# A change to a kernel

A Trainium2 kernel in raw Bass for eight cores. Each change is traced through the code before it is run; then its result is given, and at the end why.

## The inputs

From the reference program:

~~~python
kernel_name = 'mk_perceiver_d1_seqx_r4_2c4d3d'
~~~

The reference program's inputs, by name, type and shape, before any split over the cores:

~~~text
x: float32 [32, 64, 256]
ctx_1024: float32 [32, 1601, 256]
fside_1x16xSxS2_0: float32 [1, 16, 64, 1601]
L0_xattn_wq: float32 [256, 16, 16]
L0_xattn_bq: float32 [16, 16]
L0_xattn_wk: float32 [256, 16, 16]
L0_xattn_bk: float32 [16, 16]
L0_xattn_wv: float32 [256, 16, 16]
L0_xattn_bv: float32 [16, 16]
L0_xattn_wo: float32 [16, 16, 256]
L0_xattn_bo: float32 [256]
L0_attn_Wq: float32 [256, 2048]
L0_attn_Wk: float32 [256, 256]
L0_attn_Wv: float32 [256, 256]
L0_attn_Wg: float32 [256, 96]
L0_attn_Wo: float32 [2048, 256]
L0_ffn_W_router: float32 [256, 8]
L0_ffn_b_router: float32 [8]
L0_ffn_W1: float32 [8, 256, 1024]
L0_ffn_b1: float32 [8, 1024]
L0_ffn_W2: float32 [8, 1024, 256]
L0_ffn_b2: float32 [8, 256]
~~~

## The kernel

This version passes the check below. Parts that the changes do not touch are left out, as marked.

~~~python
from contextlib import ExitStack
import numpy as np
import concourse.bass as bass
from concourse import mybir
F32 = mybir.dt.float32
F32R = mybir.dt.float32r
ALU = mybir.AluOpType
ACT = mybir.ActivationFunctionType
AX = mybir.AxisListType
P = 128
NCORES = 8
B_ALL, LQ, D = 32, 64, 256
B = B_ALL // NCORES
S = 1601
TOK = B * LQ
NT = TOK // P
KC = D // P
EPS = 1e-5
LOWEST = -3.0e38
BANK = 512
H, HD = 16, 16
NPAIR = H // 2
QH, NQ = 4, H // 4
PR = 2 * HD
SR = 3 * PR
NU = B * NQ
SP = S + 1
COLS = [(0, 402), (402, 400), (802, 400), (1202, 400)]
HALVES = [(0, 802), (802, S)]
NCOL = len(COLS)
ST = -(-S // P)
LAST = S - (ST - 1) * P
TB = -(-ST // 2)
PIECES = 2 * NCOL
PARTS = [(k, slice(*of)) for of in ((0, HALVES[1][0]), (HALVES[1][0], SP)) for k in range(KC)]
NEAR = {0: [3, 4], 1: [5], 2: [6], 3: [7]}
FAR = {5: [0, 1], 6: [2]}
EXP_AT = {1: (0, 0), 2: (0, 1), 4: (1, 0), 5: (1, 1)}
C_AT = {(0, 3): 0, (0, 6): 1, (1, 0): 2, (1, 1): 3}
PROJECTIONS = [("k", 0, j) for j in range(NCOL)] + [("v", f) for f in range(TB)] + [("k", 1, j) for j in range(NCOL)]
PROJECT_AT = dict(zip([(1, f) for f in range(2, 2 + NCOL)] + [(2, f) for f in range(TB)] + [(3, f) for f in range(NCOL)], PROJECTIONS))
FIRST_AT = {f: [2 * (f - 4), 2 * (f - 4) + 1] for f in range(4, 4 + NCOL)}
FIRST_EXP_AT = {6: [(0, 0), (0, 1)], 9: [(1, 0)], 10: [(1, 1)]}
SECOND_AT = HALVES[1][0] // P // 2
SUMS_AT, FOLD_AT, CT_AT = 1, 3, 5
NH, KV, DH = 32, 4, 64
GH = NH // KV
QC = NH * DH // P
CH = GH // 2
UNITS = NT * KV
RING = 4
HEADS_OUT_AT, NORM_SUMS_AT, NORM_AT = (0, 2), (0, 4), (0, 6)
TURN_NORMED_AT, KEEP_NORMED_AT = (1, 0), (1, 1)
FILL_AT = {(1, 2): (0, 0), (1, 3): (0, 1), (1, 4): (1, 0), (1, 5): (1, 1), (1, 6): (2, 1), (2, 0): (3, 0), (2, 1): (3, 1),
           (2, 2): (4, 0), (2, 3): (4, 1), (3, 5): (5, 0), (3, 6): (5, 1), (NQ, 0): (6, 0), (NQ, 1): (6, 1)}
KEEP_AT = {(1, 4): 0, (1, 6): 1, (2, 0): 2, (2, 2): 3, (2, 4): 4, (NQ, 0): 5, (NQ, 2): 6}
GATES_AT, MASK_AT = (2, 1), (1, 5)
FIRST_SCORES_AT, FIRST_TOPS_AT = {(2, 4): 0, (2, 6): 1, (NQ, 2): 2}, {(2, 6): 0, (3, 1): 1, (NQ, 2): 2}
FIRST_EXPS_AT = {(3, 0): [(0, 0)], (3, 1): [(0, 1)], (3, 3): [(1, 0)], (3, 5): [(1, 1)], (NQ, 2): [(2, 0), (2, 1)]}
FIRST_SCALE_AT = {(3, 4): (0,), (3, 5): (1,)}
FIRST_TURN_AT, FIRST_TURNED_AT = {(NQ, 0): 0, (NQ, 1): 1}, {(NQ, 1): [0, 1]}
FIRST = 2
IN_HALVES = (UNITS - 2, UNITS - 1)
FILL_AFTER = {1: [0, 1], 2: [2, 3, 4], 3: [5, 6]}
PROJECTED = max(FILL_AFTER) + 1
FIRST_SUMS_AT, FIRST_NORM_AT, TURN_FIRST_AT, KEEP_FIRST_AT = KV + 2, KV + 3, KV + 4, KV + 5
HIGH_AT = {2: (0, 1), 6: (1, 0)}
SUM_STEPS = 2
LN = 3
MASKED = -1.0e30
NE, FF = 8, 1024
FC = FF // P
UPB = FC // 2
WHOLE_UPB = 2
class Region:
    def __init__(self, at, end):
        self.at, self.end = at, end
class Phase:
    def __init__(self, sync, gpsimd, tensor, scalar, vector, done=None):
        self.sync, self.gpsimd, self.tensor, self.scalar, self.vector, self.done = sync, gpsimd, tensor, scalar, vector, done or {}
class Shared:
    pass
def rows_of(t):
    return P if t < ST - 1 else LAST
def layer_norm(dve, nc, x_all, stats, mv, std, xn, chain, std_ready):
    for j in range(NT):
# ... lines 87 to 97 left out
def layer_norm_root(pool, nc, std, minus_half, chain, std_ready):
    pool.wait_ge(chain, 2 * NT + 1)
    nc.gpsimd.tensor_tensor(std[:, :], std[:, :], minus_half[:, :], ALU.pow).then_inc(std_ready, 1)
def cross_attention(nc, dram, sb, bank, sem, keep):
# ... lines 102 to 107 left out
    raw_c = sb(Region(low_at, early.end), "raw_c", [P, KC, SP])
    wk, wv = pair(early, "wk", [P, KC, D]), pair(early, "wv", [P, KC, D])
    raw_wk, raw_wv = sb(early, "raw_wk", [P, KC, D]), sb(early, "raw_wv", [P, KC, D])
    keep.when_projected = Region(keep.early_again.at, early.at)
    KT = pair(early, "KT", [P, SP])
    keep.when_stacked, keep.always = Region(keep.when_projected.end, early.at), Region(early.at, early.end)
    bias = sb(scored, "bias", [P, NPAIR, S])
    stack = sb(scored, "stack", [P, 2, 2, SP], F32R)
    V = [sb(late, f"V{r}", [P, ST, D]) for r in range(2)]
    probs = [sb(late, f"probs{r}", [P, 2, S]) for r in range(2)]
    PT = [sb(late, f"PT{r}", [P, 2, QH * LQ]) for r in range(2)]
    queries = sb(late, "queries", [P, NPAIR, TOK])
    QS = [sb(late, f"QS{r}", [P, 2, 2, LQ], F32R) for r in range(2)]
# ... lines 121 to 124 left out
    bk, bv, bq = sb(late, "bk", [P, KC]), sb(late, "bv", [P, 2]), sb(late, "bq", [P, KC])
    top = [sb(late, f"top{r}", [P, 2, NCOL]) for r in range(2)]
    neg_max = [sb(late, f"neg_max{r}", [P, 2]) for r in range(2)]
    total = [sb(late, f"total{r}", [P, 2, 2]) for r in range(2)]
    inverse = [sb(late, f"inverse{r}", [P, 2]) for r in range(2)]
    stats, mv, std = sb(late, "q_stats", [P, NT, 6]), sb(late, "q_mv", [P, NT, 2]), sb(late, "q_std", [P, NT])
    wq, rows_q = sb(keep.starting, "wq", [P, KC, D]), sb(keep.starting, "rows_q", [P, KC, TOK])
    xn, xnT = sb(keep.starting, "q_xn", [P, NT, D]), sb(keep.starting, "q_xnT", [P, KC, TOK])
    score_bank, turn_bank, proj_bank, out_bank = bank[0:2], bank[2:4], bank[4:6], bank[6:8]
    wk_loaded, wv_loaded, x_loaded, wq_loaded = sem("wk_loaded"), sem("wv_loaded"), sem("x_loaded"), sem("wq_loaded")
    ident_loaded, bk_loaded, q_loaded, bo_loaded = sem("ident_loaded"), sem("bk_loaded"), sem("q_loaded"), sem("bo_loaded")
    late_loaded, bias_loaded = sem("late_loaded"), [sem(f"bias_loaded{a}") for a in range(NQ)]
# ... lines 137 to 139 left out
    q_stacked = [sem(f"q_stacked{a}") for a in range(2)]
    c_loaded, c_high, c_ready = [sem(f"c_loaded{i}") for i in range(2 * KC)], sem("c_high"), sem("c_ready")
    qs_high, raw_ready, qs_ready = sem("qs_high"), sem("raw_ready"), sem("qs_ready")
    p_filled, k_high, p_kept = sem("c_projected"), sem("k_high"), sem("c_projection_kept")
    stacked = [[sem(f"stacked{r}_{i}") for i in range(2)] for r in range(2)]
# ... lines 145 to 152 left out
    ONE, TWO = 1, 2
    STACK_PARTS = 3
    FULL = 16 * STACK_PARTS
    def turn_of(b, a, f):
        n = (b * NQ + a) * TB + f
        return n % 2, n // 2
    def k_before(b, c, j):
        return (b * KC + c) * NCOL + j
    def before_projection(b, event):
        return b * len(PROJECTIONS) + PROJECTIONS.index(event)
    def projected(b, event):
        return before_projection(b, event) + 1
    def bank_of(b, event):
        return proj_bank[before_projection(b, event) % 2]
    def before_group(a, f):
        return (a, f - 1) if f else (a - 1, TB - 1)
    def after(b, a):
        return (b, a + 1) if a + 1 < NQ else (b + 1, 0)
    def unit(b, a):
        return b * NQ + a
    def tiles_of(f):
        return range(2 * f, min(2 * f + 2, ST))
    def sync(sp, meanwhile):
        chunked = lambda ap: ap.rearrange("(k p) n -> p k n", p=P)
        def load_context(b):
            if b:
                sp.wait_ge(p_filled, len(PROJECTIONS) * b)
            for i, (k, cols) in enumerate(PARTS):
                sp.dma_start(raw_c[:, k, cols], dram["ctxT"][b, k, :, cols]).then_inc(c_loaded[i], 16)
        def stack_keys(u, i):
            b, a = u // NQ, u % NQ
            sp.wait_ge(p_kept, projected(b, ("k", a // 2, NCOL - 1)))
            if u >= 2:
                sp.wait_ge(s_read, PIECES * (u - 2) + NCOL * (i + 1) + TWO)
            rows = slice((2 * (a % 2) + i) * PR, (2 * (a % 2) + i + 1) * PR)
            for n, part in enumerate((KT[0], KT[0], KT[1])):
                sp.dma_start(stack[n * PR:(n + 1) * PR, u % 2, i, :].bitcast(F32),
                             part[rows, :].bitcast(F32)).then_inc(stacked[u % 2][i], 16)
        def load_bias(a):
            sp.dma_start(bias[:, 2 * a:2 * a + 2, :], dram["bias"][2 * a:2 * a + 2].rearrange("r p s -> p r s")).then_inc(bias_loaded[a], 16)
        def spread_queries(a):
            sp.wait_ge(q_kept, KC)
            for p in range(2 * a, 2 * a + 2):
                for n in range(STACK_PARTS):
                    sp.dma_start(queries[n * PR:(n + 1) * PR, p::NPAIR // KC, :], rows_q[p * PR:(p + 1) * PR, :, :]).then_inc(q_stacked[a], 16)
        sp.dma_start(x_all[:, :, :], dram["x"].rearrange("(t p) d -> p t d", p=P)).then_inc(x_loaded, 16)
        sp.dma_start(ident[:, :], dram["ident"]).then_inc(ident_loaded, 16)
        sp.dma_start(raw_wk[:, :, :], chunked(dram["wk"])).then_inc(wk_loaded, 16)
        load_context(0)
        sp.dma_start(raw_wv[:, :, :], chunked(dram["wv"])).then_inc(wv_loaded, 16)
        load_bias(0)
        load_bias(1)
        sp.dma_start(bo_x[:, :], dram["bo_x"]).then_inc(bo_loaded, 16)
        sp.dma_start(bv[:, :], dram["bv"]).then_inc(late_loaded, 16)
        sp.dma_start(fold[:, :, :], dram["fold"]).then_inc(late_loaded, 16)
        for a in range(2):
            spread_queries(a)
        for u in range(2):
            for i in range(2):
                stack_keys(u, i)
        load_bias(2)
        for u in range(2, NU):
            if u % NQ == 2 and u // NQ + 1 < B:
                load_context(u // NQ + 1)
            for i in range(2):
                stack_keys(u, i)
            if u == 2:
                load_bias(3)
            meanwhile(sp, u)
    def gpsimd(pool):
        def context_low(b, i):
            if b and i == 0:
                pool.wait_ge(qs_ready, 2 * unit(b, 0))
            k, cols = PARTS[i]
            pool.wait_ge(c_high, 2 * KC * b + i + 1)
            nc.gpsimd.tensor_tensor(cT[1][:, k, cols], raw_c[:, k, cols], cT[0][:, k, cols].bitcast(F32),
                                    ALU.subtract).then_inc(c_ready, 1)
        def stack_queries(b, a):
            r, u = a % 2, unit(b, a)
            low = slice(PR, 2 * PR)
            q = lambda rows, i: queries[rows, 2 * a + i:2 * a + i + 1, b * LQ:(b + 1) * LQ].to_broadcast([rows.stop - rows.start, 2, LQ])
            if u >= 2:
                pool.wait_ge(s_filled, PIECES * (u - 1))
            if b == 0:
                pool.wait_ge(q_stacked[a % 2], FULL * 2)
            pool.wait_ge(c_ready, 2 * KC * (b + 1))
            if u:
                pool.wait_ge(qs_ready, 2 * u)
            for i in range(2):
                nc.gpsimd.tensor_tensor(QS[r][0:SR, i, :, :], q(slice(0, SR), i), pairmask[0:SR, :, :], ALU.mult).then_inc(qs_high, 1)
            pool.wait_ge(qs_high, 2 * u + 2)
            for i in range(2):
                nc.gpsimd.tensor_tensor(raw_q[low, i, :, :], q(low, i), pairmask[low, :, :], ALU.mult).then_inc(raw_ready, 1)
            pool.wait_ge(raw_ready, 2 * u + 2)
            for i in range(2):
                nc.gpsimd.tensor_tensor(QS[r][low, i, :, :], raw_q[low, i, :, :], QS[r][low, i, :, :].bitcast(F32),
                                        ALU.subtract).then_inc(qs_ready, 1)
        nc.gpsimd.memset(keep.minus_half[:, :], -0.5).then_inc(half_ready, 1)
        pool.wait_ge(half_ready, 1)
        layer_norm_root(pool, nc, std, keep.minus_half, chain, std_ready)
        pool.wait_ge(c_ready, 2 * KC - 1)
        context_low(0, 2 * KC - 1)
        pool.wait_ge(q_loaded, 2 * 16)
        stack_queries(0, 0)
        stack_queries(0, 1)
        pool.wait_ge(normed, 1)
        pool.wait_ge(qs_ready, 4)
        pool.wait_ge(bo_loaded, 16)
        nc.gpsimd.tensor_tensor(x_all[:, :, :], x_all[:, :, :],
                                bo_x[:, :].rearrange("p (a n) -> p a n", a=1).to_broadcast([P, NT, D]), ALU.add).then_inc(keep.bo_added, 1)
        for b in range(B):
            stack_queries(b, 2)
            stack_queries(b, 3)
            if b + 1 < B:
                for i in range(2 * KC):
                    context_low(b + 1, i)
            if b + 1 < B:
                stack_queries(b + 1, 0)
                stack_queries(b + 1, 1)
    def tensor(pe, meanwhile):
        def three(to, left, right):
            todo = [(k, x, y) for k in range(KC) for x, y in ((0, 0), (0, 1), (1, 0))]
            for i, (k, x, y) in enumerate(todo):
                last = nc.tensor.matmul(to, left(k, x), right(k, y), start=(i == 0), stop=(i == len(todo) - 1))
            return last
        def project(b, event):
            n = before_projection(b, event)
            if event in (PROJECTIONS[0], PROJECTIONS[NCOL // 2]):
                pe.wait_ge(c_ready, 2 * KC * b + KC * (1 + PROJECTIONS.index(event) // 2))
            if n >= 2:
                pe.wait_ge(p_kept, n - 1)
            to = bank_of(b, event)
            if event[0] == "k":
                c, (at, n) = event[1], COLS[event[2]]
                last = three(to[:, 0:n], lambda k, x: wk[x][:, k, c * P:(c + 1) * P], lambda k, y: cT[y][:, k, at:at + n])
            else:
                for t in tiles_of(event[1]):
                    n = rows_of(t)
# ... lines 291 to 293 left out
        def project_queries(c):
            for k in range(KC):
                last = nc.tensor.matmul(turn_bank[c][:, 0:TOK], wq[:, k, c * P:(c + 1) * P], xnT[:, k, :], start=(k == 0), stop=(k == KC - 1))
            last.then_inc(q_filled, 1)
        def piece(b, a, m):
            u = unit(b, a)
            i, (at, n) = m // NCOL, COLS[m % NCOL]
            if m == 0:
                pe.wait_ge(qs_ready, 2 * u + 2)
            if m % NCOL == 0:
                pe.wait_ge(stacked[u % 2][i], FULL * (u // 2 + 1))
            pe.wait_ge(s_read, PIECES * u + m - 1 + TWO)
            nc.tensor.matmul(score_bank[m % 2][:, 0:n], QS[u % 2][0:SR, i, :, :], stack[0:SR, u % 2, i, at:at + n],
                             start=True, stop=True).then_inc(s_filled, 1)
        def turn(b, a, f):
            u = unit(b, a)
            r, before = turn_of(b, a, f)
            if f == 0:
# ... lines 312 to 321 left out
        def weigh(b, a, f):
            r, before = turn_of(b, a, f)
            if a == 0:
                pe.wait_ge(p_kept, projected(b, ("v", f)))
            if f == 0:
                u = unit(b, a)
                pe.wait_ge(scaled, u - 1 + TWO)
                if a % 2:
# ... lines 330 to 338 left out
        def fold_heads(b, a):
            pe.wait_ge(out_read, unit(b, a) + 1)
            for h in range(QH):
                last = nc.tensor.matmul(out_bank[a % 2][(h % 2) * LQ:(h % 2 + 1) * LQ, D + (h // 2) * HD:D + (h // 2 + 1) * HD],
                                        raw_out[a % 2][:, h % 2, :], fold[:, h, :], start=True, stop=True)
            last.then_inc(folded, 1)
        def turn_heads(b):
            pe.wait_ge(scaled, NQ * (b + 1) + TWO)
            nc.tensor.transpose(out_bank[1][:, 384:512], by_query[:, :, :], ident[:, :]).then_inc(ct_turned, 1)
        def step(b, a):
            u = unit(b, a)
            for f in range(TB):
                for m in NEAR.get(f, []) if u + 1 < NU else []:
                    piece(*after(b, a), m)
                for m in FAR.get(f, []) if u + 2 < NU else []:
# ... lines 354 to 377 left out
        last.then_inc(xT_filled, 1)
        pe.wait_ge(wq_loaded, 16)
        pe.wait_ge(xT_kept, 1)
        project_queries(0)
# ... lines 382 to 405 left out
    def keep_turned(eng, copy, b, a, f):
        r, before = turn_of(b, a, f)
        n, m = rows_of(2 * f), len(tiles_of(f))
        eng.wait_ge(t_filled[r], before + 1)
        if before:
            eng.wait_ge(t_used[r], before)
        copy(PT[r][0:n, 0:m, :], turn_bank[r][0:n, 0:m * D].rearrange("p (t c) -> p t c", t=m)).then_inc(t_kept[r], 1)
    def scalar(act, meanwhile):
        def context_high(b, i):
            k, cols = PARTS[i]
            act.wait_ge(c_loaded[i], 16 * (b + 1))
            nc.scalar.copy(cT[0][:, k, cols], raw_c[:, k, cols]).then_inc(c_high, 1)
        def keep_k(b, c, j):
            at, n = COLS[j]
            if j == 0:
                for r in range(2):
                    for i in range(2):
                        if b or c:
                            act.wait_ge(stacked[r][i], FULL * (KC * b + c))
            act.wait_ge(p_filled, projected(b, ("k", c, j)))
            nc.scalar.activation(KT[0][:, at:at + n], bank_of(b, ("k", c, j))[:, 0:n], ACT.Identity,
                                 bias=bk[:, c:c + 1]).then_inc(k_high, 1)
        def keep_queries(c):
            act.wait_ge(q_filled, c + 1)
            nc.scalar.activation(rows_q[:, c, :], turn_bank[c][:, 0:TOK], ACT.Identity,
                                 bias=bq[:, c:c + 1], scale=float(HD) ** -0.5).then_inc(q_kept, 1)
        def exponentials(b, a, i, half):
            u, r = unit(b, a), a % 2
            at, to = HALVES[half]
            act.wait_ge(max_ready, 2 * u + i + 1)
            if i == 0 and half == 0:
                act.wait_ge(sums_taken, u - 1 + TWO)
            nc.scalar.activation(probs[r][:, i, at:to], probs[r][:, i, at:to], ACT.Exp, bias=neg_max[r][:, i:i + 1],
                                 accum_out=total[r][:, i, half:half + 1]).then_inc(exp_done, 1)
        def keep_product(b, a):
            u = unit(b, a)
            r, before = turn_of(b, a, TB - 1)
            act.wait_ge(t_used[r], before + 1)
            act.wait_ge(folded, u - 1 + TWO)
            nc.scalar.copy(raw_out[a % 2][:, :, :], out_bank[a % 2][:, 0:2 * LQ].rearrange("p (h q) -> p h q", h=2))\
                .then_inc(out_read, 1)
# ... lines 447 to 464 left out
        act.sem_inc(folded, TWO)
        act.dma_start(wq[:, :, :], dram["wq"].rearrange("(k p) n -> p k n", p=P)).then_inc(wq_loaded, 16)
        act.dma_start(bk[:, :], dram["bk"]).then_inc(bk_loaded, 16)
        act.dma_start(bq[:, :], dram["bq"]).then_inc(q_loaded, 16)
# ... lines 469 to 490 left out
    def vector(dve, meanwhile):
        def keep_k(b, c, j):
            at, n = COLS[j]
            dve.wait_ge(k_high, k_before(b, c, j) + 1)
            nc.vector.scalar_tensor_tensor(KT[1][:, at:at + n], bank_of(b, ("k", c, j))[:, 0:n], bk[:, c:c + 1],
                                           KT[0][:, at:at + n].bitcast(F32), ALU.add, ALU.subtract).then_inc(p_kept, 1)
        def keep_v(b, f):
            dve.wait_ge(p_filled, projected(b, ("v", f)))
            n, m = rows_of(2 * f), len(tiles_of(f))
            nc.vector.tensor_copy(V[b % 2][0:n, 2 * f:2 * f + m, :],
                                  bank_of(b, ("v", f))[0:n, 0:m * D].rearrange("p (t c) -> p t c", t=m)).then_inc(p_kept, 1)
        def keep_projected(b, event):
            if event[0] == "k":
                keep_k(b, *event[1:])
            else:
                keep_v(b, *event[1:])
        def logits(b, a, m):
# ... lines 508 to 517 left out
            nc.vector.tensor_tensor_reduce(probs[r][:, i, at:at + n], score_bank[m % 2][:, 0:n],
                                           bias[:, 2 * a + i, at:at + n], 1.0, LOWEST,
                                           ALU.add, ALU.max, top[r][:, i, j:j + 1]).then_inc(s_read, 1)
            if j == NCOL - 1:
                dve.wait_ge(s_read, PIECES * u + m + 1 + TWO)
                nc.vector.tensor_reduce(neg_max[r][:, i:i + 1], top[r][:, i, :], AX.X, ALU.max,
                                        negate=True).then_inc(max_ready, 1)
        def invert_sums(b, a):
            u, r = unit(b, a), a % 2
            dve.wait_ge(exp_done, 4 * u + 4)
            dve.wait_ge(scaled, u - 1 + TWO)
            nc.vector.tensor_tensor(inverse[r][:, :], total[r][:, :, 0], total[r][:, :, 1], ALU.add).then_inc(sums_taken, 1)
            dve.wait_ge(sums_taken, u + 1 + TWO)
            nc.vector.reciprocal(inverse[r][:, :], inverse[r][:, :]).then_inc(sums_step, 1)
        def scale_heads(b, a):
            u, r = unit(b, a), a % 2
            dve.wait_ge(folded, u + 1 + TWO)
            dve.wait_ge(sums_step, u + 1)
            if a == 0 and b:
                dve.wait_ge(ct_turned, b)
            nc.vector.tensor_tensor(by_query[:, 2 * a:2 * a + 2, :], out_bank[r][:, D:D + 2 * HD].rearrange("p (i d) -> p i d", i=2),
                                    inverse[r][:, :].rearrange("p (i x) -> p i x", x=1).to_broadcast([P, 2, HD]),
                                    ALU.mult).then_inc(scaled, 1)
        def keep_heads(b):
            dve.wait_ge(ct_turned, b + 1)
            nc.vector.tensor_tensor(heads[:, :, b * LQ:(b + 1) * LQ], out_bank[1][:, 384:512].rearrange("p (h q) -> p h q", h=2),
                                    bv[:, :].rearrange("p (h x) -> p h x", x=1).to_broadcast([P, 2, LQ]), ALU.add).then_inc(ct_ready, 1)
        def step(b, a):
            u = unit(b, a)
            for f in range(TB):
                if f + 1 < TB and f % 2 == 0:
                    keep_turned(dve, nc.vector.tensor_copy, b, a, f + 1)
                for m in NEAR.get(f, []) if u + 1 < NU else []:
                    logits(*after(b, a), m)
                for m in FAR.get(f, []) if u + 2 < NU else []:
                    logits(*after(*after(b, a)), m)
                if f == SUMS_AT:
                    invert_sums(b, a)
                if f == FOLD_AT + 1 and u:
                    scale_heads((u - 1) // NQ, (u - 1) % NQ)
                if f == CT_AT + 1 and u and a == 0:
                    keep_heads(b - 1)
                if b + 1 < B and before_group(a, f) in PROJECT_AT:
                    keep_projected(b + 1, PROJECT_AT[before_group(a, f)])
                if b + 1 == B:
                    meanwhile(dve, a, f)
        def split_weights(w, raw, arrived, want, step_before):
            dve.wait_ge(arrived, want)
            nc.vector.tensor_copy(w[0][:, :, :], raw[:, :, :]).then_inc(w_step, 1)
            dve.wait_ge(w_step, step_before + 1)
            nc.vector.tensor_tensor(w[1][:, :, :], raw[:, :, :], w[0][:, :, :].bitcast(F32), ALU.subtract).then_inc(w_step, 1)
# ... lines 569 to 571 left out
        nc.vector.tensor_scalar(bq[:, :], bq[:, :], float(HD) ** -0.5, None, ALU.mult).then_inc(bq_ready, 1)
        split_weights(wk, raw_wk, wk_loaded, 16, 0)
        for i in range(2 * KC - 1):
            k, cols = PARTS[i]
            dve.wait_ge(c_high, i + 1)
            nc.vector.tensor_tensor(cT[1][:, k, cols], raw_c[:, k, cols], cT[0][:, k, cols].bitcast(F32),
                                    ALU.subtract).then_inc(c_ready, 1)
        split_weights(wv, raw_wv, wv_loaded, 16, 2)
        for j in range(NCOL):
            keep_k(0, 0, j)
        for f, event in enumerate(PROJECTIONS[NCOL:]):
            keep_projected(0, event)
            for m in FIRST_AT.get(f, []):
                logits(0, 0, m)
        for m in sum(FAR.values(), []):
            logits(0, 1, m)
        dve.wait_ge(late_loaded, 2 * 16)
        for u in range(NU):
            step(u // NQ, u % NQ)
        meanwhile(dve, NQ, 0)
        scale_heads(B - 1, NQ - 1)
        keep_heads(B - 1)
        meanwhile(dve, NQ, 2)
    done = {"heads": (ct_ready, B + ONE), "projected": (p_filled, len(PROJECTIONS) * B), "kept": (p_kept, len(PROJECTIONS) * B), "queries": (qs_ready, 2 * NU), "scored": (s_read, PIECES * NU + TWO),
            "stacked": [(stacked[r][i], FULL * NU // 2) for r in range(2) for i in range(2)]}
    return Phase(sync, gpsimd, tensor, scalar, vector, done)
def gated_attention(nc, dram, sb, bank, sem, keep, cross):
    x_all, CT, ident = keep.x_all, keep.heads, keep.ident
    projected, stacked, always, scored = keep.when_projected, keep.when_stacked, keep.always, keep.scored_again
    where = [projected, scored]
    wo_x, wk = sb(projected, "wo_x", [P, KC, D]), sb(projected, "a_wk", [P, KC, KV * 2 * DH])
    wv, wg = sb(projected, "a_wv", [P, KC, KV * DH]), sb(projected, "a_wg", [P, KC, NH * 3])
    wq, wo = sb(projected, "a_wq", [P, KC, NH * DH]), sb(scored, "a_wo", [P, QC, D])
    xn = [sb(where[j], f"a_xn{j}", [P, D]) for j in range(NT)]
    xnT = [sb(where[j], f"a_xnT{j}", [P, KC, P]) for j in range(NT)]
    xn_twice = [sb(where[j], f"xn_twice{j}", [P, KC, 2, 2, LQ]) for j in range(NT)]
    KB = [sb(where[j], f"a_KB{j}", [P, KV, 2, 2, LQ]) for j in range(NT)]
    VB = [sb(where[j], f"a_VB{j}", [P, 2, KV, 2, DH]) for j in range(NT)]
    QT = [sb((stacked, scored)[j], f"a_QT{j}", [P, QC, P]) for j in range(NT)]
    raw_causal, causal = sb(stacked, "raw_causal", [P, GH * LQ]), sb(stacked, "causal", [P, GH * LQ], F32R)
    A = [sb(scored, f"A{r}", [P, GH, LQ]) for r in range(RING)]
    AT = [sb(scored, f"AT{r}", [P, CH, 2, LQ]) for r in range(2)]
    OT = [sb(scored, f"OT{r}", [P, CH, 2, LQ]) for r in range(2)]
    ident_r, at_last = sb(always, "ident_r", [P, P], F32R), sb(always, "at_last", [P, 1])
    stats = [sb(always, f"a_stats{j}", [P, 6]) for j in range(NT)]
    mv, std = [sb(always, f"a_mv{j}", [P, 2]) for j in range(NT)], [sb(always, f"a_std{j}", [P, 1]) for j in range(NT)]
    neg_top = [sb(always, f"a_neg_top{r}", [P, GH]) for r in range(RING)]
    total = [sb(always, f"a_total{r}", [P, GH]) for r in range(RING)]
    gate = [sb(always, f"gate{j}", [P, NH * 3]) for j in range(NT)]
    gate_near, gate_mean = sb(always, "gate_near", [P, NT, NH]), sb(always, "gate_mean", [P, NT, NH])
    score_bank, turn_bank, fill_bank, out_bank, h_bank, wo_bank = bank[0:2], bank[2:4], bank[4:6], bank[6], bank[7], bank[7]
    FILLS = [("k", 0), ("q", 0), ("g", 0), ("v", 0), ("q", 1), ("q", 2), ("q", 3)]
    ON_ACT = {("k", 0), ("g", 0), ("q", 1), ("q", 3)}
    w_loaded, wq_loaded, late_loaded = sem("a_w_loaded"), sem("a_wq_loaded"), sem("a_late_loaded")
    wo_x_loaded, wo_loaded, mask_ready, zeroed = sem("wo_x_loaded"), sem("wo_loaded"), sem("mask_ready"), sem("a_zeroed")
    h_filled, h_added = sem("h_filled"), sem("h_added")
    chain, std_ready, normed = sem("a_chain"), sem("a_std_ready"), sem("a_normed")
    xT_filled, xT_kept, twice_ready = sem("a_xT_filled"), sem("a_xT_kept"), sem("twice_ready")
    p_filled, kept_act, kept_dve = sem("p_filled"), sem("p_kept_act"), sem("p_kept_dve")
    gate_step, gate_ready = sem("gate_step"), sem("gate_ready")
    s_filled, top_ready, exp_done = sem("a_s_filled"), sem("a_top_ready"), sem("a_exp_done")
    sum_step, A_ready = sem("a_sum_step"), sem("A_ready")
    exp_half, A_half = sem("a_exp_half"), sem("A_half")
    t_filled, t_kept, o_filled, o_kept = sem("a_t_filled"), sem("a_t_kept"), sem("o_filled"), sem("o_kept")
    w_filled, w_added = sem("w_filled"), sem("w_added")
    def kept_before(j, n, on_act):
        return sum((x in ON_ACT) == on_act for x in FILLS * j + FILLS[:n])
    def wait_kept(eng, j, n):
        on_act = FILLS[n] in ON_ACT
        eng.wait_ge(kept_act if on_act else kept_dve, kept_before(j, n + 1, on_act))
    def fill_at(j, n):
        return fill_bank[(j * len(FILLS) + n) % 2]
    def meanwhile_sync(sp, u):
        chunked = lambda ap: ap.rearrange("(k p) n -> p k n", p=P)
        if u == NU - 3:
            sp.wait_ge(*cross["projected"])
            sp.dma_start(wo_x[:, :, :], chunked(dram["wo_x"])).then_inc(wo_x_loaded, 16)
            sp.dma_start(wk[:, :, :], chunked(dram["a_wk"])).then_inc(w_loaded, 16)
            sp.dma_start(wv[:, :, :], chunked(dram["a_wv"])).then_inc(w_loaded, 16)
            sp.dma_start(wg[:, :, :], chunked(dram["a_wg"])).then_inc(w_loaded, 16)
            sp.dma_start(at_last[:, :], dram["at_last"]).then_inc(late_loaded, 16)
        if u == NU - 1:
            sp.dma_start(wq[:, :, :], chunked(dram["a_wq"])).then_inc(wq_loaded, 16)
            for done, count in cross["stacked"]:
                sp.wait_ge(done, count)
            sp.dma_start(raw_causal[:, :], dram["causal"]).then_inc(late_loaded, 16)
            sp.wait_ge(*cross["scored"])
            sp.dma_start(wo[:, :, :], chunked(dram["a_wo"])).then_inc(wo_loaded, 16)
    def zero(pool, j):
        nc.gpsimd.memset(KB[j][:, :, :, :, :], 0.0).then_inc(zeroed, 1)
        nc.gpsimd.memset(VB[j][:, :, :, :, :], 0.0).then_inc(zeroed, 1)
    def twice(pool, j):
        pool.wait_ge(xT_kept, j + 1)
        for half in range(2):
            last = nc.gpsimd.tensor_copy(xn_twice[j][:, :, :, half, :], xnT[j][:, :, :].rearrange("p k (b s) -> p k b s", s=LQ))
        last.then_inc(twice_ready, 1)
    def gpsimd(pool):
        pool.wait_ge(*cross["projected"])
        pool.wait_ge(*cross["queries"])
        norm_root(pool, 0)
        zero(pool, 0)
        twice(pool, 0)
        pool.wait_ge(*cross["scored"])
        zero(pool, 1)
        norm_root(pool, 1)
        twice(pool, 1)
    def heads_out(pe, j):
        if j == 0:
            pe.wait_ge(*cross["kept"])
        pe.wait_ge(wo_x_loaded, 16)
        to = fill_bank[0] if j == 0 else h_bank
        for k in range(KC):
            last = nc.tensor.matmul(to[:, 0:D], CT[:, k, j * P:(j + 1) * P], wo_x[:, k, :], start=(k == 0), stop=(k == KC - 1))
        last.then_inc(h_filled, 1)
    def turn_normed(pe, j):
        pe.wait_ge(normed, j + 1)
        to = fill_bank[1] if j == 0 else h_bank
        for k in range(KC):
            last = nc.tensor.transpose(to[:, D + k * P:D + (k + 1) * P], xn[j][:, k * P:(k + 1) * P], ident[:, :])
        last.then_inc(xT_filled, 1)
    def project(pe, j, n, part):
        kind, i = FILLS[n]
        to = fill_at(j, n)
        if part == 0:
# ... lines 696 to 698 left out
            if (kind, i) == ("q", 0):
                pe.wait_ge(wq_loaded, 16)
            if kind == "v":
                pe.wait_ge(twice_ready, j + 1)
            if n >= 2:
                wait_kept(pe, j, n - 2)
            elif j:
                wait_kept(pe, j - 1, n - 2 + len(FILLS))
        if kind == "q" or kind == "k":
            w = wq if kind == "q" else wk
            for c in range(2 * part, 2 * part + 2):
                for k in range(KC):
# ... lines 711 to 721 left out
    def scores(pe, m):
        j, kv = m // KV, m % KV
        if m == 0:
            pe.wait_ge(mask_ready, 2)
# ... lines 726 to 739 left out
    def turn(pe, m):
        if m >= 2:
            pe.wait_ge(t_kept, m - 1)
        for c in range(CH):
            if m in IN_HALVES and c == 0:
                pe.wait_ge(A_half, IN_HALVES.index(m) + 1)
            elif c == (CH // 2 if m in IN_HALVES else 0):
                pe.wait_ge(A_ready, m + 1)
            last = nc.tensor.transpose(turn_bank[m % 2][:, c * P:(c + 1) * P], A[m % RING][:, 2 * c:2 * c + 2, :], ident[:, :])
        last.then_inc(t_filled, 1)
    def weigh(pe, m):
        j, kv = m // KV, m % KV
        if kv == 0:
            wait_kept(pe, j, FILLS.index(("v", 0)))
        pe.wait_ge(t_kept, m + 1)
        if m:
            pe.wait_ge(o_kept, m)
        for half in range(2):
            last = nc.tensor.matmul(out_bank[:, half * CH * LQ:(half + 1) * CH * LQ],
                                    VB[j][:, half, kv, :, :], AT[m % 2][:, :, half, :], start=True, stop=True)
        last.then_inc(o_filled, 1)
    def gated_out(pe, m):
        j, kv = m // KV, m % KV
        pe.wait_ge(o_kept, m + 1)
        if m == 0:
            pe.wait_ge(wo_loaded, 16)
        elif kv == 0:
            pe.wait_ge(w_added, j)
        for c in range(CH):
            last = nc.tensor.matmul(wo_bank[:, 0:D], OT[m % 2][:, c, :, :], wo[:, kv * CH + c, :],
                                    start=(kv == 0 and c == 0), stop=(kv == KV - 1 and c == CH - 1))
        last.then_inc(w_filled, 1)
    def meanwhile_tensor(pe, a, f):
        if (a, f) == HEADS_OUT_AT:
            heads_out(pe, 0)
        if (a, f) == TURN_NORMED_AT:
            turn_normed(pe, 0)
        if (a, f) in FILL_AT:
            project(pe, 0, *FILL_AT[a, f])
        if (a, f) in FIRST_SCORES_AT:
            scores(pe, FIRST_SCORES_AT[a, f])
        if (a, f) in FIRST_TURN_AT:
            turn(pe, FIRST_TURN_AT[a, f])
# ... lines 783 to 802 left out
    def keep_projection(eng, j, n, copy):
        kind, i = FILLS[n]
        src = fill_at(j, n)
        eng.wait_ge(p_filled, j * len(FILLS) + n + 1)
        if kind == "q":
            if (j, i) == (0, 0):
# ... lines 809 to 819 left out
    def keep_on_vector(dve, j, n):
        keep_projection(dve, j, n, lambda o, s, by: nc.vector.tensor_scalar(o, s, by, None, ALU.mult)).then_inc(kept_dve, 1)
    def keep_on_scalar(act, j, n):
        if FILLS[n][0] == "g":
            act.wait_ge(p_filled, j * len(FILLS) + n + 1)
            nc.scalar.activation(gate[j][:, :], fill_at(j, n)[:, 0:NH * 3], ACT.Exp, scale=-1.0).then_inc(kept_act, 1)
        else:
            keep_projection(act, j, n, lambda o, s, by: nc.scalar.activation(o, s, ACT.Copy, scale=by)).then_inc(kept_act, 1)
    def norm_sums(dve, j):
        if j == 0:
            dve.wait_ge(keep.bo_added, 1)
        dve.wait_ge(h_filled, j + 1)
        nc.vector.tensor_tensor(x_all[:, j, :], (fill_bank[0] if j == 0 else h_bank)[:, 0:D], x_all[:, j, :], ALU.add).then_inc(h_added, 1)
        dve.wait_ge(h_added, j + 1)
        nc.vector.bn_stats(stats[j][:, :], x_all[:, j, :]).then_inc(chain, 1)
        dve.wait_ge(chain, LN * j + 1)
        nc.vector.bn_aggr(mv[j][:, :], stats[j][:, :]).then_inc(chain, 1)
        dve.wait_ge(chain, LN * j + 2)
        nc.vector.tensor_scalar(std[j][:, :], mv[j][:, 1:2], EPS, None, ALU.add).then_inc(chain, 1)
    def norm_root(pool, j):
        pool.wait_ge(chain, LN * (j + 1))
        nc.gpsimd.tensor_tensor(std[j][:, :], std[j][:, :], keep.minus_half[:, 0:1], ALU.pow).then_inc(std_ready, 1)
    def norm(dve, j):
        dve.wait_ge(std_ready, j + 1)
        nc.vector.tensor_scalar(xn[j][:, :], x_all[:, j, :], mv[j][:, 0:1], std[j][:, :], ALU.subtract, ALU.mult).then_inc(normed, 1)
    def keep_normed(act, j):
        act.wait_ge(xT_filled, j + 1)
        nc.scalar.copy(xnT[j][:, :, :], (fill_bank[1] if j == 0 else h_bank)[:, D:2 * D].rearrange("p (k t) -> p k t", k=KC)).then_inc(xT_kept, 1)
    def gates(dve, j):
        wait_kept(dve, j, FILLS.index(("g", 0)))
        nc.vector.tensor_scalar(gate[j][:, :], gate[j][:, :], 1.0, None, ALU.add).then_inc(gate_step, 1)
        dve.wait_ge(gate_step, 2 * j + 1)
        nc.vector.reciprocal(gate[j][:, :], gate[j][:, :]).then_inc(gate_step, 1)
        dve.wait_ge(gate_step, 2 * j + 2)
        dve.wait_ge(late_loaded, 2 * 16)
        by_kind = gate[j][:, :].rearrange("p (h k) -> p h k", k=3)
        nc.vector.tensor_tensor(gate_near[:, j, :], by_kind[:, :, 1], by_kind[:, :, 2], ALU.add).then_inc(gate_ready, 1)
        nc.vector.tensor_scalar(gate_mean[:, j, :], by_kind[:, :, 0], at_last[:, 0:1], None, ALU.mult).then_inc(gate_ready, 1)
    def tops(dve, m):
        r = m % RING
        dve.wait_ge(s_filled, m + 1)
        if m >= RING:
            dve.wait_ge(exp_done, m - RING + 1)
        nc.vector.tensor_reduce(neg_top[r][:, :], score_bank[m % 2][:, :].rearrange("p (h s) -> p h s", h=GH),
                                AX.X, ALU.max, negate=True).then_inc(top_ready, 1)
# ... lines 865 to 880 left out
        before = SUM_STEPS * (m + len([u for u in IN_HALVES if u < m]) + (part or 0))
# ... lines 882 to 899 left out
    def keep_turned(act, m):
        act.wait_ge(t_filled, m + 1)
        if m >= 2:
            act.wait_ge(o_filled, m - 1)
        nc.scalar.copy(AT[m % 2][:, :, :, :], turn_bank[m % 2][:, :].rearrange("p (c b t) -> p c b t", c=CH, b=2)).then_inc(t_kept, 1)
    def keep_out(act, m):
        act.wait_ge(o_filled, m + 1)
        if m >= 2:
            act.wait_ge(w_filled, m - 1)
        nc.scalar.copy(OT[m % 2][:, :, :, :].rearrange("p c b t -> p b c t"),
                       out_bank[:, :].rearrange("p (b c t) -> p b c t", b=2, c=CH)).then_inc(o_kept, 1)
    def add_out(dve, j):
        dve.wait_ge(w_filled, KV * (j + 1))
        nc.vector.tensor_tensor(x_all[:, j, :], wo_bank[:, 0:D], x_all[:, j, :], ALU.add).then_inc(w_added, 1)
    def meanwhile_vector(dve, a, f):
# ... lines 915 to 954 left out
    def meanwhile_scalar(act, a, f):
        if (a, f) == KEEP_NORMED_AT:
            keep_normed(act, 0)
        if (a, f) in KEEP_AT and FILLS[KEEP_AT[a, f]] in ON_ACT:
            keep_on_scalar(act, 0, KEEP_AT[a, f])
        for m in FIRST_TURNED_AT.get((a, f), []):
            keep_turned(act, m)
        for m, part in FIRST_EXPS_AT.get((a, f), []):
            exponentials(act, m, part)
# ... lines 964 to 982 left out
def experts(nc, dram, out, sb, bank, sem, keep, cross, gated):
# ... lines 984 to 1016 left out
    def b2_place(e, j):
        return NT * max(2 * e - 1, 0) + j
    def share_place(e, j):
        return NT * min(2 * e + 2, 2 * NE - 1) + j
    def down_to(e, j):
        return bank[6][:, 0:D] if e == NE - 1 and j else down_bank[e % 2][:, j * D:(j + 1) * D]
    def sync(sp):
        def load_weights(e, n):
            if e >= 2:
                sp.wait_ge(w_low[n], e - 1)
            if e == 2 and n == 0:
                sp.wait_ge(up_filled, WHOLE_UPB)
            sp.dma_start(raws[n][e % 2][:, :, :], dram[names[n]][e].rearrange("(k p) f -> p k f", p=P)).then_inc(raw_loaded[n][e % 2], 16)
# ... lines 1030 to 1048 left out
    def weights_low(eng, engine, e, n):
        w = ws[n][e % 2]
        eng.wait_ge(w_high[n], e + 1)
        engine.tensor_tensor(w[1][:, :, :], raws[n][e % 2][:, :, :], w[0][:, :, :].bitcast(F32), ALU.subtract).then_inc(w_low[n], 1)
    def norm_sums(dve, j):
        done, count = gated["added"]
        dve.wait_ge(done, count - (NT - 1 - j))
        nc.vector.bn_stats(stats[j][:, :], x_all[:, j, :]).then_inc(chain, 1)
        dve.wait_ge(chain, LN * j + 1)
        nc.vector.bn_aggr(mv[j][:, :], stats[j][:, :]).then_inc(chain, 1)
        dve.wait_ge(chain, LN * j + 2)
        nc.vector.tensor_scalar(std[j][:, :], mv[j][:, 1:2], EPS, None, ALU.add).then_inc(chain, 1)
    def norm_root(pool, j):
        pool.wait_ge(chain, LN * (j + 1))
        nc.gpsimd.tensor_tensor(std[j][:, :], std[j][:, :], keep.minus_half[:, 0:1], ALU.pow).then_inc(std_ready, 1)
    def norm(dve, j):
        dve.wait_ge(std_ready, j + 1)
        nc.vector.tensor_scalar(xn[:, j, :], x_all[:, j, :], mv[j][:, 0:1], std[j][:, :], ALU.subtract, ALU.mult).then_inc(normed, 1)
    turned = lambda j, k: turn_bank[(j + k) % 2][:, j * TOK:j * TOK + P]
    of_tile = lambda to, j, k: to[:, k, j * P:(j + 1) * P]
    def turn_normed(pe, j):
        pe.wait_ge(normed, j + 1)
        for k in range(KC):
            nc.tensor.transpose(turned(j, k), xn[:, j, k * P:(k + 1) * P], ident[:, :]).then_inc(xT_filled, 1)
    def keep_whole(act, j):
        for k in range(KC):
            act.wait_ge(xT_filled, KC * j + k + 1)
            nc.scalar.copy(of_tile(xnT, j, k), turned(j, k)).then_inc(xT_kept, 1)
    def keep_high(act, j):
        for k in range(KC):
            nc.scalar.copy(of_tile(allT[0], j, k), turned(j, k)).then_inc(xT_high, 1)
    def keep_low(dve, j):
        for k in range(KC):
            dve.wait_ge(xT_high, KC * j + k + 1)
            nc.vector.tensor_tensor(of_tile(allT[1], j, k), turned(j, k), of_tile(allT[0], j, k).bitcast(F32), ALU.subtract).then_inc(all_kept, 1)
    def meanwhile_tensor(pe, n):
        if n == TURN_FIRST_AT:
            turn_normed(pe, 0)
    def meanwhile_scalar(act, n):
        if n in HIGH_AT:
            weights_high(act, nc.scalar.copy, *HIGH_AT[n])
        if n == KEEP_FIRST_AT:
            keep_whole(act, 0)
            keep_high(act, 0)
    def meanwhile_vector(dve, n):
        if n == FIRST_SUMS_AT:
            norm_sums(dve, 0)
        if n == FIRST_NORM_AT:
            norm(dve, 0)
        if n == KEEP_FIRST_AT:
            keep_low(dve, 0)
    def gpsimd(pool):
        weights_high(pool, nc.gpsimd.tensor_copy, 0, 0)
        weights_low(pool, nc.gpsimd, 0, 0)
        weights_low(pool, nc.gpsimd, 0, 1)
        norm_root(pool, 0)
        weights_low(pool, nc.gpsimd, 1, 0)
        norm_root(pool, 1)
        for e in range(2, NE):
            weights_low(pool, nc.gpsimd, e, 0)
    def route(pe, j):
        pe.wait_ge(loaded, 64)
        pe.wait_ge(xT_kept, KC * (j + 1))
        for k in range(KC):
            last = nc.tensor.matmul(route_bank[:, j * NE:(j + 1) * NE], xnT[:, k, j * P:(j + 1) * P], wr[:, k, :],
                                    start=(k == 0), stop=(k == KC - 1))
        last.then_inc(r_filled, 1)
    def tensor(pe):
        def up_whole(j, q):
            for half in range(2):
                f, at = 2 * q + half, half * TOK + j * P
                for k in range(KC):
                    last = nc.tensor.matmul(up_bank[q][:, at:at + P], raw_w1[0][:, k, f * P:(f + 1) * P], of_tile(xnT, j, k),
                                            start=(k == 0), stop=(k == KC - 1))
            return last
# ... lines 1124 to 1128 left out
        def three(to, left, right, n_k):
            todo = [(k, x, y) for k in range(n_k) for x, y in ((0, 0), (0, 1), (1, 0))]
            for i, (k, x, y) in enumerate(todo):
                last = nc.tensor.matmul(to, left(k, x), right(k, y), start=(i == 0), stop=(i == len(todo) - 1))
            return last
# ... lines 1134 to 1171 left out
    def weights_high(eng, copy, e, n):
        eng.wait_ge(raw_loaded[n][e % 2], 16 * (e // 2 + 1))
        if e:
            eng.wait_ge(w_low[n], e)
        if e >= 2:
            eng.wait_ge(*((down_filled, NT * (e - 1)) if n else (up_filled, UPB * (e - 1))))
        copy(ws[n][e % 2][0][:, :, :], raws[n][e % 2][:, :, :]).then_inc(w_high[n], 1)
    def scalar(act):
# ... lines 1180 to 1213 left out
        at = 1 + 2 * NT
# ... lines 1215 to 1234 left out
    def vector(dve):
# ... lines 1236 to 1238 left out
        def h_low(e):
            r = e % 2
            for q in range(UPB):
                dve.wait_ge(up_read, UPB * e + q + 1)
                nc.vector.tensor_tensor(hT[r][1][:, 2 * q:2 * q + 2, :], h_raw[q % 2][:, :, :],
                                        hT[r][0][:, 2 * q:2 * q + 2, :].bitcast(F32), ALU.subtract).then_inc(h_kept, 1)
        def to_x(n, j, source, e):
            if n >= NT:
                dve.wait_ge(added, n - NT + 1)
            nc.vector.scalar_tensor_tensor(x_all[:, j, :], source, share[:, e * NT + j:e * NT + j + 1], x_all[:, j, :],
                                           ALU.mult, ALU.add).then_inc(added, 1)
        def add_b2(e):
            for j in range(NT):
                to_x(b2_place(e, j), j, b2[:, e, :], e)
        def add_share(e):
            for j in range(NT):
                dve.wait_ge(down_filled, NT * e + (j + 1 if e == NE - 1 else NT))
                to_x(share_place(e, j), j, down_to(e, j), e)
        dve.wait_ge(b2_loaded, 16)
# ... lines 1258 to 1271 left out
def build_program(nc, dram, out):
    with ExitStack() as ctx:
        SIZE = nc.sbuf_bytes_remaining() if callable(nc.sbuf_bytes_remaining) else nc.sbuf_bytes_remaining
        SIZE = SIZE // 128 * 128 - 256
        arena = ctx.enter_context(nc.sbuf_tensor("arena", [P, SIZE // 4], F32))
        base = nc.sbuf_base - SIZE
        def region(at, size):
            return Region(at, at + size)
        def sb(where, name, shape, dt=F32):
            size = -(-4 * int(np.prod(shape[1:])) // 32) * 32
            assert where.at + size <= where.end, (name, where.at + size - where.end)
            tensor = nc.alloc_sbuf_tensor_at(name, shape, dt, offset=where.at)
            where.at += size
            return tensor
        EARLY, SCORED, WEIGHTS = 55296, 76992, 65536
# ... lines 1287 to 1290 left out
        at = lambda r, skip=0: region(r.at + skip, r.end - r.at - skip)
# ... lines 1292 to 1300 left out
        bank = [ctx.enter_context(nc.psum_tensor(f"bank{n}", [P, BANK], F32)) for n in range(8)]
        sem = lambda name: ctx.enter_context(nc.semaphore(name))
# ... lines 1303 to 1308 left out
        def _(sp):
            cross.sync(sp, meanwhile.sync)
            ffn.sync(sp)
        @block.gpsimd
        def _(pool):
            cross.gpsimd(pool)
            gated.gpsimd(pool)
            ffn.gpsimd(pool)
        @block.tensor
        def _(pe):
            cross.tensor(pe, meanwhile.tensor)
            gated.tensor(pe, between.tensor)
            ffn.tensor(pe)
        @block.scalar
        def _(act):
            cross.scalar(act, meanwhile.scalar)
            gated.scalar(act, between.scalar)
            ffn.scalar(act)
        @block.vector
        def _(dve):
            cross.vector(dve, meanwhile.vector)
            gated.vector(dve, between.vector)
            ffn.vector(dve)
SPLIT = ("x", "ctxT")
def laid_out(inputs):
# ... lines 1334 to 1339 left out
    r = {
# ... lines 1341 to 1366 left out
        "causal": np.tile(np.where(query[:, None] >= np.arange(LQ)[None, :], f(0), f(MASKED)), (1, GH)),
        "at_last": np.where(query == LQ - 1, f(1 / LQ), f(0))[:, None],
        "which": np.tile(np.arange(NE, dtype=f), (P, 1)),
    }
    return {k: c(v) for k, v in r.items()}
def kernel(**inputs):
# ... lines 1373 to 1378 left out
    dram = {name: nc.dram_tensor("in_" + name, of_core(name, 0).shape, mybir.dt.from_np(v.dtype), kind="ExternalInput").ap()
            for name, v in arrays.items()}
    out = nc.dram_tensor("out", (TOK, D), F32, kind="ExternalOutput").ap()
# ... lines 1382 to 1386 left out
~~~

## The check

Each version is built for the chip and then run in the instruction-level simulator with its race detector on. The run must end, and the outputs must be finite and agree with the reference within bounds. A version can fail by a data race, a semaphore race, a deadlock, NaN or inf, wrong values, a read of memory that it has not written, or a refusal by the build. The simulator fills memory that was never written with NaN and refuses most reads of bytes that still belong to an earlier tile.

## Change 1, to the kernel above

~~~diff
--- before.py
+++ after.py
@@ -36,9 +36,10 @@
 NEAR = {0: [3, 4], 1: [5], 2: [6], 3: [7]}
 FAR = {5: [0, 1], 6: [2]}
 EXP_AT = {1: (0, 0), 2: (0, 1), 4: (1, 0), 5: (1, 1)}
-C_AT = {(0, 3): 0, (0, 6): 1, (1, 0): 2, (1, 1): 3}
+C_AT = {(1, 0): 0, (1, 1): 1, (1, 2): 2, (1, 3): 3}
 PROJECTIONS = [("k", 0, j) for j in range(NCOL)] + [("v", f) for f in range(TB)] + [("k", 1, j) for j in range(NCOL)]
-PROJECT_AT = dict(zip([(1, f) for f in range(2, 2 + NCOL)] + [(2, f) for f in range(TB)] + [(3, f) for f in range(NCOL)], PROJECTIONS))
+PROJECT_FROM = TB + 4
+PROJECT_AT = dict(zip([divmod(PROJECT_FROM + n, TB) for n in range(len(PROJECTIONS))], PROJECTIONS))
 FIRST_AT = {f: [2 * (f - 4), 2 * (f - 4) + 1] for f in range(4, 4 + NCOL)}
 FIRST_EXP_AT = {6: [(0, 0), (0, 1)], 9: [(1, 0)], 10: [(1, 1)]}
 SECOND_AT = HALVES[1][0] // P // 2
@@ -212,17 +213,17 @@
                 stack_keys(u, i)
         load_bias(2)
         for u in range(2, NU):
+            for i in range(2):
+                stack_keys(u, i)
             if u % NQ == 2 and u // NQ + 1 < B:
                 load_context(u // NQ + 1)
-            for i in range(2):
-                stack_keys(u, i)
-            if u == 2:
+            if u == 3:
                 load_bias(3)
             meanwhile(sp, u)
     def gpsimd(pool):
         def context_low(b, i):
-            if b and i == 0:
-                pool.wait_ge(qs_ready, 2 * unit(b, 0))
+            if b and i in (0, KC):
+                pool.wait_ge(qs_ready, 2 * (unit(b, 0) - (1 if i == 0 else 0)))
             k, cols = PARTS[i]
             pool.wait_ge(c_high, 2 * KC * b + i + 1)
             nc.gpsimd.tensor_tensor(cT[1][:, k, cols], raw_c[:, k, cols], cT[0][:, k, cols].bitcast(F32),
@@ -235,7 +236,7 @@
                 pool.wait_ge(s_filled, PIECES * (u - 1))
             if b == 0:
                 pool.wait_ge(q_stacked[a % 2], FULL * 2)
-            pool.wait_ge(c_ready, 2 * KC * (b + 1))
+            pool.wait_ge(c_ready, 2 * KC * (b + 1) + (KC if a == NQ - 1 and b + 1 < B else 0))
             if u:
                 pool.wait_ge(qs_ready, 2 * u)
             for i in range(2):
@@ -262,9 +263,12 @@
                                 bo_x[:, :].rearrange("p (a n) -> p a n", a=1).to_broadcast([P, NT, D]), ALU.add).then_inc(keep.bo_added, 1)
         for b in range(B):
             stack_queries(b, 2)
+            if b + 1 < B:
+                for i in range(KC):
+                    context_low(b + 1, i)
             stack_queries(b, 3)
             if b + 1 < B:
-                for i in range(2 * KC):
+                for i in range(KC, 2 * KC):
                     context_low(b + 1, i)
             if b + 1 < B:
                 stack_queries(b + 1, 0)
@@ -599,7 +603,7 @@
     x_all, CT, ident = keep.x_all, keep.heads, keep.ident
     projected, stacked, always, scored = keep.when_projected, keep.when_stacked, keep.always, keep.scored_again
     where = [projected, scored]
-    wo_x, wk = sb(projected, "wo_x", [P, KC, D]), sb(projected, "a_wk", [P, KC, KV * 2 * DH])
+    wo_x, wk = sb(always, "wo_x", [P, KC, D]), sb(projected, "a_wk", [P, KC, KV * 2 * DH])
     wv, wg = sb(projected, "a_wv", [P, KC, KV * DH]), sb(projected, "a_wg", [P, KC, NH * 3])
     wq, wo = sb(projected, "a_wq", [P, KC, NH * DH]), sb(scored, "a_wo", [P, QC, D])
     xn = [sb(where[j], f"a_xn{j}", [P, D]) for j in range(NT)]
@@ -643,15 +647,16 @@
         return fill_bank[(j * len(FILLS) + n) % 2]
     def meanwhile_sync(sp, u):
         chunked = lambda ap: ap.rearrange("(k p) n -> p k n", p=P)
-        if u == NU - 3:
+        if u == NQ:
+            sp.dma_start(wo_x[:, :, :], chunked(dram["wo_x"])).then_inc(wo_x_loaded, 16)
+        if u == NU - 2:
             sp.wait_ge(*cross["projected"])
-            sp.dma_start(wo_x[:, :, :], chunked(dram["wo_x"])).then_inc(wo_x_loaded, 16)
             sp.dma_start(wk[:, :, :], chunked(dram["a_wk"])).then_inc(w_loaded, 16)
             sp.dma_start(wv[:, :, :], chunked(dram["a_wv"])).then_inc(w_loaded, 16)
             sp.dma_start(wg[:, :, :], chunked(dram["a_wg"])).then_inc(w_loaded, 16)
             sp.dma_start(at_last[:, :], dram["at_last"]).then_inc(late_loaded, 16)
+            sp.dma_start(wq[:, :, :], chunked(dram["a_wq"])).then_inc(wq_loaded, 16)
         if u == NU - 1:
-            sp.dma_start(wq[:, :, :], chunked(dram["a_wq"])).then_inc(wq_loaded, 16)
             for done, count in cross["stacked"]:
                 sp.wait_ge(done, count)
             sp.dma_start(raw_causal[:, :], dram["causal"]).then_inc(late_loaded, 16)
~~~

### Trace

1. The hunks, in order.
- C_AT: the high copies of the next batch move from (0,3),(0,6),(1,0),(1,1) to (1,0)..(1,3). Touches cT[0], raw_c, c_high.
- PROJECT_FROM/PROJECT_AT: the 15 projections start at group 11. Touches bank[4:6], KT, V, p_filled, p_kept.
- sync: stack_keys goes before load_context, and load_bias(3) moves to u == 3.
- context_low and stack_queries: new qs_ready and c_ready targets.
- gpsimd loop: lows 0,1 come between stack_queries(b,2) and (b,3), lows 2,3 after.
- wo_x moves from `projected` to `always`.
- meanwhile_sync: wo_x loads at u == 4; wk, wv, wg, at_last and wq load at u == 14.

2. Numbers. ST = 13, TB = 7, NCOL = 4, NU = 16, 15 projections per batch. divmod(11+n, 7) gives k0 at (1,4),(1,5),(1,6),(2,0), v at (2,1)..(2,6),(3,0), and k1 at (3,1)..(3,4). All 15 keys are distinct and none passes (3,6). The vector keep uses before_group, so keeps run one group later, the last at (3,5), inside the same batch. p_filled and p_kept still total 60.

3. Can the first projection outrun its context? project(1, k0 j0) waits c_ready >= 4 + 2*(1+0) = 6, which is lows 0 and 1 of batch 1, the first column halves for k = 0,1. PARTS orders them so. j = 2 waits 4 + 2*(1+1) = 8, and j = 1 ends at column 802, inside the first half. The waits cover the operands.

4. Does the pool order match its new targets? b = 0: stack_queries(0,2) brings qs_ready to 6; low(1,0) waits 2*(4-1) = 6; stack_queries(0,3) waits c_ready >= 4+2 = 6, just issued by lows 0,1, and then qs_ready >= 6; it brings qs_ready to 8; low(1,2) waits 2*4 = 8. stack_queries(1,0) waits c_ready >= 8. A middle trip, b = 1: after (1,2) qs_ready is 14, low(2,0) waits 2*(8-1) = 14, (1,3) waits c_ready >= 10, low(2,2) waits 16. Last, b = 3: a = 3 waits 16 with no addend, and c_ready totals 16. Every target is reached by an earlier instruction of the queue.

5. Can the pool and the others form a cycle? low(1,0), low(1,1) need c_high 5 and 6, from the scalar groups u = 1, f = 0,1. stack_queries(0,3) needs s_filled >= 16, unit 1's last piece, issued at u = 0, f = 3. Its result is needed by unit 3's first piece at FAR, u = 1, f = 5, four groups after the copies. Lows 2,3 need the copies of f = 2,3 and serve the projection at (1,6). stack_queries(1,0) needs s_filled >= 24, reached at u = 1, f = 3, and is used at u = 2, f = 5. For b = 1 the same distances hold: c_high 9,10 at u = 5, f = 0,1, against QS use at u = 5, f = 5. The scalar step body is left out; the tables it is driven by show no backward demand.

6. Sync order. stack_keys(2,i) waits p_kept >= 15 and s_read >= 6 and 10, all from the opening. load_context(1) then waits p_filled >= 15. For u = 6: stack_keys(6,1) waits s_read >= 32+8+2 = 42, unit 4's piece 7, at u = 3, f = 3, and p_kept >= 30, reached at u = 3, f = 5. load_context(2) follows, and its copies are due at u = 5, f = 0. Before that load, stack 6 waits only on work that needs batch 1, already loaded, so no cycle. For u = 10: p_kept 45 comes at u = 7, with copies at u = 9.

7. KT overwrite. keep_k(1,0,0), at (1,4), waits stacked >= FULL*2, that is units 2 and 3. stack_keys(3,1) waits s_read >= 18, reached at u = 0, f = 3, and load_context(1) ahead of it is already free. keep_k(1,1,0) at (3,1) waits FULL*3, units 4 and 5; stack 5 needs unit 3's piece 7, at u = 2, f = 3. keep_k(2,0,0) at u = 5 needs unit 7 stacked; stack_keys(7,1) needs s_read up to unit 5's piece 7, at u = 4, f = 3, and sits behind load_context(2), whose p_filled >= 30 is met at u = 3, f = 4. All are satisfiable and the guards stay in place.

8. Are raw_c and cT overwritten too soon? load_context(b) still waits p_filled >= 15*b, and every projection of the older batch reads both cT halves. context_high waits c_loaded[i]. Even if raw_c shares bytes with cT[1] (the name low_at hints so, allocation lines left out), the same wait covers those readers.

9. load_bias(3) at u = 3: it follows stack_keys(3,1), free at u = 0, f = 3; logits(0,3,0) needs it at u = 1, f = 5. The load is later than before, so earlier users of those bytes are no closer. The logits wait is left out but not edited.

10. Space for wo_x in `always`. With raw_c aliased, EARLY = 55296 holds: cT pair 2*12832 = 25664, wk and wv pairs 8192, raw_wk and raw_wv 4096, KT pair 2*6432 = 12864; sum 50816, leaving 4480. In always: ident_r 512, at_last 32, stats, mv, std 192, neg_top 128, total 128, gate 768, gate_near and gate_mean 512; sum 2272. With wo_x 2048: 4320. That leaves 160 bytes. This rests on the left-out lines placing nothing else there; the fit is close but positive.

11. Is wo_x at u = 4 safe against earlier users of those bytes? They lie beyond KT, clear of the projection operands and of KT itself. Should keep.starting overlap them, its tiles (wq, rows_q, xn, xnT) are consumed for the queries; SP at u = 4 has waited s_read for unit 2's last piece, which depends on QS built after `q_stacked` reached FULL*2 for both halves. heads_out still waits `wo_x_loaded` and cross["kept"], so PE reads filled bytes, and bank 4 stays protected.

12. Later loads. At u == 14, `sp.wait_ge(*cross["projected"])` (60, reached at u = 11, f = 4) precedes wk, wv, wg and wq, which all sit between early_again.at and KT, in bytes whose readers are projections. stack_keys(14,1) needs unit 12's piece 7, at u = 11, f = 3. The fills begin at u = 13, f = 2, so there is no circular demand. wq no longer follows stack 15, but its region ends before KT, so stacking does not read it. The other `projected` tiles shift down by 2048 bytes under the same guards. How the experts reuse the region is left out.

13. V slots: keep_v writes V[(b+1)%2] at (2,2) or later; its readers were batch b-1, whose folded count the vector has already waited for in scale_heads. This closes.

14. Forecast: no printed fault. The riskiest access is the early wo_x load into `always`, closed by the s_read wait in stack_keys(4,i) together with the region starting after KT. The residual doubt is the 160-byte margin and unseen aliasing. A pass is expected.

Verdict before the run: it passes the check (chance of passing: 82 in 100).

### Result

The version passed the check. It also gave the right result on a Trainium2 chip.

## Why change 1 passed

A near version failed with a data race:

~~~text
RaceCondition: Serialization hazard (Pool instruction with Q7 core 0 reading SBUF partitions 32-47 then Pool instruction with Q7 core 2 reading SBUF partitions 32-47): the earlier instruction is Pool instruction #35 and engine Pool is only synchronized with Pool instructions through #33 when the current instruction issues; two Q7 cores both reading, or both writing, the same 16 SBUF partitions at the same time can corrupt data and hang the Pool engine (seen on trn2 hardware). Make the Pool engine wait for the earlier instruction's completion before it issues the current one.
Earlier instruction:
[cut]
~~~

From that version to this one:

~~~diff
--- before.py
+++ after.py
@@ -223,4 +223,6 @@
     def gpsimd(pool):
         def context_low(b, i):
+            if b and i in (0, KC):
+                pool.wait_ge(qs_ready, 2 * (unit(b, 0) - (1 if i == 0 else 0)))
             k, cols = PARTS[i]
             pool.wait_ge(c_high, 2 * KC * b + i + 1)
@@ -235,4 +237,5 @@
             if b == 0:
                 pool.wait_ge(q_stacked[a % 2], FULL * 2)
+            pool.wait_ge(c_ready, 2 * KC * (b + 1) + (KC if a == NQ - 1 and b + 1 < B else 0))
             if u:
                 pool.wait_ge(qs_ready, 2 * u)
~~~

The place most likely to break is the split of Pool work in the loop that now runs `stack_queries(b, 2)`, two `context_low` calls, `stack_queries(b, 3)`, then two more. The `low` slice starts at partition 32, so Q7 core 0 of those subtracts reads partitions 32-47. `context_low` starts at 0, so core 2 reads the same 16 partitions. Two cores both reading, or both writing, the same 16 partitions are a hazard, and Pool's program order does not remove it; the message states this rule.

The near version lacks both waits of the printed diff. Its message has core 0 reading 32-47, then core 2 reading them, with Pool synchronized only through #33 while #35 is unfinished. The numbers do not name the lines, but the printed waits leave one pairing. Only the `low` multiplies and subtracts of `stack_queries` start at partition 32, and the `raw_ready` wait completes the multiplies before the subtracts issue, so #35 is a `low` subtract. The next `stack_queries` and the `x_all` add both wait on `qs_ready` first, so the later instruction is a `context_low`, which in the near version does not wait on `qs_ready`.

Here `pool.wait_ge(qs_ready, 2 * (unit(b, 0) - (1 if i == 0 else 0)))` asks 6 before low (1,0), the total after unit 2, and 8 before low (1,2), the total after unit 3. In the other direction the `c_ready` wait asks 4 + 2 = 6 before `stack_queries(0, 3)`, so both inserted lows are complete. `stack_queries(1, 0)` asks 8. The older single `i == 0` wait would not fit the new split: it asks 8 before low (1,0), a total that only the later `stack_queries(0, 3)` of the same queue reaches.

The trace in hindsight. The forecast was right. Step 4 decided it: its targets 6, 6, 8, 8 and 14, 10, 16 recount correctly, and they are the completed totals of the preceding Pool work. The step tested them only for reachability, though, and did not say that they keep core 0 and core 2 apart on partitions 32-47. Step 14 ranked the `wo_x` load as riskiest instead. Steps 5, 8, 9, 10 and 11 leaned on left-out lines (the scalar step, the value of `low_at`, the logits wait, other tiles in `always`, `keep.starting`). The result settles that the tile sizes fit, that no cycle forms, and that the early `wo_x` load and the moved weight loads drew no race report; the 160-byte margin itself stays unconfirmed.

To carry over. When Pool instructions with different start partitions are interleaved anew, recount the completion waits at every switch in both directions, since different Q7 cores may then touch the same 16 partitions.
